# A change to a kernel

A Trainium2 kernel in raw Bass. Each change is traced through the code before it is run; then its result is given, and at the end why.

## The inputs

From the reference program:

~~~python
kernel_name = 'mk_vit_tower_d1_tok_img256_r4_b56edf'
~~~

The reference program's inputs, by name, type and shape:

~~~text
x: float32 [8, 64, 128, 64]
L0_tok_W: float32 [64, 1152]
L0_attn_w_qkv: float32 [64, 1536]
L0_attn_w_out: float32 [512, 64]
L0_attn_b_out: float32 [64]
L0_ffn_router_w1: float32 [64, 32]
L0_ffn_router_b1: float32 [32]
L0_ffn_router_w2: float32 [32, 6]
L0_ffn_router_b2: float32 [6]
L0_ffn_expert_w1: float32 [6, 64, 64]
L0_ffn_expert_b1: float32 [6, 64]
L0_ffn_expert_w2: float32 [6, 64, 64]
L0_ffn_expert_b2: float32 [6, 64]
L0_ffn_expert_w3: float32 [6, 64, 64]
L0_ffn_expert_b3: float32 [6, 64]
~~~

## The kernel

This version passes the check below. Parts that the changes do not touch are left out, as marked.

~~~python
from contextlib import ExitStack
import numpy as np
import concourse.bass as bass
from concourse import mybir
F32 = mybir.dt.float32
F32R = mybir.dt.float32r
ALU = mybir.AluOpType
ACT = mybir.ActivationFunctionType
AX = mybir.AxisListType
B, C, T, V = 8, 64, 128, 64
PATCH, STRIDE = 16, 8
NP = (T + STRIDE - PATCH) // STRIDE + 1
# ... lines 13 to 15 left out
P = 128
NT = TOK // P
CH = 512
NK = CH // P
H = 8
E = 6
PAIRS = E // 2
UNITS = PAIRS * 2
RH = 32
# ... lines 25 to 27 left out
WROWS = 32
# ... lines 29 to 38 left out
def value(n):
    return n.register * n.scale + n.offset if isinstance(n, Count) else n
# ... lines 41 to 64 left out
def build(nc, x, wfold, w_qkv, wqT, w_out, b_out, rw1, rb1, rw2, rb2, w1, b1, w2, b2, w3, b3,
          fold, ident, sel, lower, halves, out):
    with ExitStack() as ctx:
        def sb(name, shape, dt=F32):
            return ctx.enter_context(nc.sbuf_tensor(name, shape, dt))
        def sem(name):
            return ctx.enter_context(nc.semaphore(name))
        bank = [ctx.enter_context(nc.psum_tensor(f"bank{n}", [P, CH], F32)) for n in range(8)]
        hturn_ps, u_ps, y_ps = bank[0], bank[1], bank[2]
        xturn_ps = bank[0:2]
        wturn_ps, tok_ps = bank[3], bank[3]
# ... lines 76 to 83 stand in the diff
        tap = sb("tap", [P, 2, 4, D])
        ident_sb = sb("ident_sb", [P, P])
        wkv = sb("wkv", [P, 2 * H, D])
        wkv_h = sb("wkv_h", [P, 2 * H, D], F32R)
# ... lines 88 to 98 left out
        w2_sb = sb("w2_sb", [P, PAIRS, P])
# ... lines 100 to 110 left out
        rb1_sb = sb("rb1_sb", [RH, 1])
# ... lines 112 to 114 left out
        sel_r = sb("sel_r", [2 * WROWS, PAIRS * P], F32R)
# ... lines 116 to 118 left out
        hT = sb("hT", [P, CH])
# ... lines 120 to 123 left out
        xnT = sb("xnT", [P, 2 * CH], F32R)
# ... lines 125 to 131 left out
        moment = sb("moment", [P, CH])
# ... lines 133 to 135 left out
        h2 = sb("h2", [P, NT, D])
        h2_keep = sb("h2_keep", [P, NT, D])
        f_tok = sb("f_tok", [P, NT, D])
        f_split = sb("f_split", [P, NT, 2 * D], F32R)
        fT = sb("fT", [P, 2 * CH], F32R)
        rhid = sb("rhid", [RH, 2 * CH])
        rt = {n: sb("rt_" + n, [P, NT, E]) for n in ("logit", "shifted", "exp", "prob", "rank",
                                                     "chosen", "shifted2", "exp2", "kept", "weight")}
        rs = {n: sb("rs_" + n, [P, NT]) for n in ("max", "sum", "rsum", "pmax", "sum2", "rsum2")}
        above = sb("above", [P, NT, E, E])
        equal = sb("equal", [P, NT, E, E])
        before = sb("before", [P, NT, E, E])
        outrank = sb("outrank", [P, NT, E, E])
# ... lines 149 to 155 stand in the diff
        lnst = {s: {n: sb(f"ln{s}_{n}", [P, NT] + ([6] if n == "stats" else []))
                    for n in ("stats", "diff", "m2", "diff2", "var", "std", "rstd", "mean")}
                for s in "ab"}
        centred = sb("centred", [P, NT, D])
# ... lines 160 to 174 left out
        tok_done = sem("tok_done")
        hT_ready = sem("hT_ready")
        h_turned = sem("h_turned")
# ... lines 178 to 181 left out
        xn_turned = sem("xn_turned")
        xnT_ready = sem("xnT_ready")
# ... lines 184 to 197 left out
        h2_ready = sem("h2_ready")
        h2_kept = sem("h2_kept")
        lnb = sem("lnb")
        lnb_std = sem("lnb_std")
        f_turned = sem("f_turned")
        fT_ready = sem("fT_ready")
        rh_done = sem("rh_done")
        rh_ready = sem("rh_ready")
        logits_done = sem("logits_done")
        route = sem("route")
        route_exp = sem("route_exp")
# ... lines 209 to 211 left out
        hid1_ready = sem("hid1_ready")
        z2_done = sem("z2_done")
        wb_done = sem("wb_done")
        hid2_ready = sem("hid2_ready")
        hidw_ready = sem("hidw_ready")
        z3_done = sem("z3_done")
        outT_ready = sem("outT_ready")
        out_turned = sem("out_turned")
        out_ready = sem("out_ready")
        out_stored = sem("out_stored")
        LN_VAR = NT + 5
        LN_NORMED = NT + 9
        LN_STEPS = LN_NORMED + 2
        ROUTE_STEPS = 20
        def wait(eng, s, count):
            if isinstance(count, Count) or count > 0:
                eng.wait_ge(s, value(count))
# ... lines 229 to 242 left out
        def _(sp):
            def load_x(b):
                b = value(b)
                for j in range(2):
                    src = x[b, :, :, :].rearrange("c (m q) v -> c m (q v)", q=STRIDE)
# ... lines 248 to 259 left out
            for j in range(2):
                for half in range(2):
                    first = half * STRIDE + 4 * j
# ... lines 263 to 265 left out
            def step(i, do_t, do_a, do_b, do_c, more=True):
# ... lines 267 to 269 left out
                if do_c:
                    sp.wait_ge(out_ready, value(i))
                    for a in range(2):
                        dst = out[value(i - 1)].rearrange("(v c a k) o -> a v c (k o)", c=2, a=2, k=NK)
# ... lines 274 to 285 left out
            sp.wait_ge(out_stored, 2 * 16 * B)
        @block.tensor
        def _(pe):
# ... lines 289 to 293 left out
            for kv in range(2):
                for q in range(4):
                    last = pe.transpose(f_ps[2][:, (kv * 4 + q) * D:(kv * 4 + q + 1) * D],
                                        wkv[0:D, kv * H + 2 * q:kv * H + 2 * q + 2, :],
                                        ident_sb[0:D, 0:D])
            last.then_inc(prep_turned, 1)
            pe.wait_ge(prep_act, 1)
            for h in range(H):
                r = slice(64 * (h % 2), 64 * (h % 2) + 64)
                last = pe.matmul(bank[0][r, (h // 2) * D:(h // 2 + 1) * D], wkvT[r, 0, h // 2, :],
                                 wqT_sb[r, h // 2, :], start=True, stop=True)
            last.then_inc(prep_mul, 1)
            for h in range(H):
                r = slice(64 * (h % 2), 64 * (h % 2) + 64)
                for copy in range(2):
                    col = (h // 2) * D
                    last = pe.matmul(bank[1 + h % 2][64 * copy:64 * copy + 64, col:col + D],
                                     wkvT[r, 1, h // 2, :], wo_sb[r, h // 2, :],
                                     start=True, stop=True)
            last.then_inc(prep_mul, 1)
# ... lines 314 to 316 left out
            def tokens(b, part):
                if part == 0:
                    pe.wait_ge(x_loaded, value(160 * b + 160))
                for n in (2 * part, 2 * part + 1):
                    half, s = n // 4, n % 4
                    for c in range(2):
                        last = pe.matmul(tok_ps[64 * c:64 * c + 64, :], tap[:, half, s, :],
                                         xt[:, 8 * c + half:8 * c + half + 8, s, :],
                                         start=(n == 0), stop=(n == 7))
                if part == 3:
                    last.then_inc(tok_done, 1)
            def scaled_products(b):
                pe.wait_ge(moment_copied, value(b + 1))
                pe.wait_ge(squared, value(2 * NT * b + 2 * NT))
                for h in range(H):
                    last = pe.matmul(u_ps[64 * (h % 2):64 * (h % 2) + 64, (h // 2) * D:(h // 2 + 1) * D],
                                     moment[:, h * D:(h + 1) * D], vo[:, h % 2, h // 2, :],
                                     start=True, stop=True)
                last.then_inc(u_done, 1)
            def gate_matrix(b):
                pe.wait_ge(u_copied, value(b + 1))
                for q in range(4):
                    last = pe.matmul(g_ps[:, 0:D], qkT[:, q].rearrange("p c i -> p (c i)"),
                                     u_sb[:, q, :], start=(q == 0), stop=(q == 3))
                last.then_inc(g_done, 1)
            def attention(b):
                pe.wait_ge(g_split, value(2 * b + 2))
                for n in range(NT):
                    for g in (g_h, g_l):
                        last = pe.matmul(y_ps[:, group(n) * D:(group(n) + 1) * D],
                                         xnT[:, n * P:(n + 1) * P], g[:, :],
                                         start=(g is g_h), stop=(g is g_l))
# ... lines 349 to 354 stand in the diff
                    for k in range(NK):
                        last = pe.transpose(hturn_ps[:, k * P:(k + 1) * P], hT[:, k * P:(k + 1) * P],
# ... lines 357 to 370 stand in the diff
                        wait(pe, outT_ready, c)
                    else:
                        pe.wait_ge(hid1_ready, value(UNITS * c + u - 2))
                    for w in (w1_h, w1_l):
                        last = pe.matmul(f_ps[u % 3][:, :], w[:, pair * P:(pair + 1) * P],
# ... lines 376 to 395 stand in the diff
                        pe.matmul(z3_ps[:, :], b3_st[:, :], wT[:, :], start=True, stop=False)
                    pe.wait_ge(hidw_ready, value(UNITS * c + 2 * pair + 2))
                    for ch in range(2):
                        pe.matmul(z3_ps[64 * ch:64 * ch + 64, :], w3_sb[:, pair, :],
                                  hidw[(2 * pair + ch) % 4][:, :], start=False,
# ... lines 401 to 408 stand in the diff
                    pe.wait_ge(lnb, value(LN_STEPS * b + LN_STEPS))
                    if do_c:
                        pe.wait_ge(wT_ready, value(c + 1))
                    for ch in range(2):
                        for k in range(NK):
                            last = pe.transpose(fturn_ps[ch][:, k * P:(k + 1) * P],
                                                f_split[:, group(ch * NK + k), :].bitcast(F32),
                                                ident_sb[:, :])
                        last.then_inc(f_turned, 1)
                def router_hidden():
                    pe.wait_ge(fT_ready, value(2 * b + 2))
                    for ch in range(2):
                        for w in (rw1_h, rw1_l):
                            last = pe.matmul(rh_ps[ch][:, :], w[:, :], fT[:, ch * CH:(ch + 1) * CH],
                                             start=(w is rw1_h), stop=(w is rw1_l))
                        last.then_inc(rh_done, 1)
                def logits():
                    pe.wait_ge(rh_ready, value(2 * b + 2))
                    for n in range(NT):
                        last = pe.matmul(logit_ps[:, group(n) * 8:group(n) * 8 + E],
                                         rhid[:, n * P:(n + 1) * P], rw2_sb[:, :], start=True, stop=True)
                    last.then_inc(logits_done, 1)
                def turn_xn():
                    pe.wait_ge(lna, value(LN_STEPS * a + LN_STEPS))
                    if do_b:
                        pe.wait_ge(u_copied, value(b + 1))
                    for ch in range(2):
                        for k in range(NK):
                            last = pe.transpose(xturn_ps[ch][:, k * P:(k + 1) * P],
                                                xn_split[:, group(ch * NK + k), :].bitcast(F32),
                                                ident_sb[:, :])
                        last.then_inc(xn_turned, 1)
                def keys(n):
                    for half in range(2):
                        m = 2 * n + half
                        if m == 0:
                            pe.wait_ge(xnT_ready, value(2 * a + 2))
                        elif m == 2:
                            if do_b:
                                pe.wait_ge(h2_ready, value(b + 1))
                        elif m >= 3:
                            pe.wait_ge(squared, value(2 * NT * a + m - 2))
                        for w in (wkv_h, wkv_l):
                            last = pe.matmul(bank[m % 3][:, :], xnT[:, n * P:(n + 1) * P],
                                             w[:, half * H:(half + 1) * H, :],
                                             start=(w is wkv_h), stop=(w is wkv_l))
                        last.then_inc(kv_done, 1)
                def moments(n, a=a):
                    if n == 0:
                        if do_b:
                            pe.wait_ge(route, value(ROUTE_STEPS * b + 1))
                    pe.wait_ge(scaled_ready, value(NT * a + n + 2))
                    for tile in (n, n + 1):
# ... lines 462 to 467 stand in the diff
                    turn_weights()
                    first(0)
                if do_b:
                    moments(NT - 2, b)
                if do_c:
                    first(1)
                if do_b:
                    scaled_products(b)
                if do_c:
                    first(2)
                if do_b:
                    gate_matrix(b)
                if do_c:
                    first(3)
                    first(4)
                if do_b:
# ... lines 484 to 542 stand in the diff
        @block.scalar
        def _(act):
            for dst, src in (
                (ident_sb[:, :], ident),
# ... lines 547 to 555 left out
                (rb1_sb[:, :], rb1), (rw2_sb[:, :], rw2), (rb2_bc[:, :], rb2.partition_broadcast(P)),
                (sel_sb[:, :], sel), (lower_bc[:, :], lower.partition_broadcast(P)),
                (halves_sb[:, :], halves),
            ):
                act.dma_start(dst, src).then_inc(weights_loaded, 16)
            act.wait_ge(zeroed, 3)
            for q in range(2):
                act.dma_start(w2_sb[64 * q:64 * q + 64, :, 64 * q:64 * q + 64],
                              w2.rearrange("(p q) h f -> q h p f", q=2)[q]).then_inc(patched, 16)
                act.dma_start(rw1_sb[64 * q:64 * q + 64, 0:RH], rw1).then_inc(patched, 16)
# ... lines 566 to 568 left out
            for n in range(2):
                act.wait_ge(taps_mul, n + 1)
                nc.scalar.activation(taps_sb[:, n * CH:(n + 1) * CH], f_ps[n][0:PATCH * CG, :],
                                     ACT.Copy).then_inc(taps_copied, 1)
            act.wait_ge(prep_turned, 1)
            nc.scalar.activation(wkvT[:, :, :, :], f_ps[2][:, :].rearrange(
                "p (a q j) -> p a q j", a=2, q=4), ACT.Copy).then_inc(prep_act, 1)
            act.wait_ge(prep_mul, 2)
            nc.scalar.activation(qkT[:, :, :, :], bank[0][:, 0:4 * D].rearrange("p (q i) -> p q i", q=4)
                                 .unsqueeze(2).broadcast_to([P, 4, 2, D]), ACT.Copy,
                                 scale=1.0 / TOK).then_inc(prep_act, 1)
            for n in range(2):
                nc.scalar.activation(vo[:, n], bank[1 + n][:, 0:4 * D].rearrange(
# ... lines 582 to 587 stand in the diff
                        act.wait_ge(kv_done, value(2 * NT * a + m + 1))
                        if half == 0:
                            wait(act, reduced, NT * a + n - 3)
                        nc.scalar.activation(squares[n % 4][:, half * H:(half + 1) * H, :],
                                             bank[m % 3][:, :].rearrange("p (h d) -> p h d", d=D),
                                             ACT.Square).then_inc(squared, 1)
                def std(n):
# ... lines 595 to 610 stand in the diff
                if do_a:
                    act.wait_ge(h_turned, value(a + 1))
                    wait(act, bias_added, a)
                    wait(act, lna, LN_STEPS * a)
                    nc.scalar.activation(h_tok[:, :, :], hturn_ps[:, :].rearrange("p (g o) -> p g o", o=D),
                                         ACT.Copy).then_inc(h_ready, 1)
                if do_c:
# ... lines 618 to 629 stand in the diff
                    wait(act, g_done, b)
                    nc.scalar.activation(u_sb[:, :, :], u_ps[:, 0:4 * D].rearrange(
                        "p (q o) -> p q o", q=4), ACT.Copy).then_inc(u_copied, 1)
# ... lines 633 to 710 stand in the diff
            nc.gpsimd.memset(w2_sb[:, :, :], 0.0).then_inc(zeroed, 1)
            nc.gpsimd.memset(rw1_sb[:, :], 0.0).then_inc(zeroed, 1)
            nc.gpsimd.memset(b3_sb[:, :], 0.0).then_inc(zeroed, 1)
            pool.wait_ge(weights_loaded, 16 * 17)
            def step(i, do_t, do_a, do_b, do_c):
                a = i + 1
                if do_a:
                    pool.wait_ge(h_ready, value(a + 1))
                    wait(pool, h2_ready, a)
                    nc.gpsimd.tensor_tensor(h_bias[:, :, :], h_tok[:, :, :],
                                            bout_bc[:, :].unsqueeze(1).broadcast_to([P, NT, D]),
                                            ALU.add).then_inc(bias_added, 1)
                    for n in range(NT):
                        pool.wait_ge(rstd_ready, value((NT * a + 2 * (n // 2) + 2)))
                        wait(pool, moment_done, NT * a + n - 3)
# ... lines 726 to 732 left out
        def _(dve):
# ... lines 734 to 738 left out
            vec.tensor_reduce(wmean[:, :], wkv[:, :, :], AX.X, ALU.add, negate=True).then_inc(prep, 1)
            dve.wait_ge(prep, 2)
            vec.scalar_tensor_tensor(wkv[:, :, :], wmean[:, :].unsqueeze(2).broadcast_to([P, 2 * H, D]),
                                     1.0 / D, wkv[:, :, :], ALU.mult, ALU.add).then_inc(prep, 1)
# ... lines 743 to 748 left out
            vec.tensor_copy(sel_r[:, :], sel_sb[:, :]).then_inc(prep, 1)
# ... lines 750 to 760 left out
            for q in range(2):
                r = slice(WROWS * q, WROWS * (q + 1))
                vec.scalar_tensor_tensor(b3_st[r, D * q:D * (q + 1)], b3_l[r, :], halves_sb[r, 1:2],
                                         b3_hm[r, :], ALU.mult, ALU.add).then_inc(prep, 1)
# ... lines 765 to 767 left out
            def norm_stats(src, st, chain, base):
                for g in range(NT):
                    vec.bn_stats(st["stats"][:, g, :], src[:, g, :]).then_inc(chain, 1)
# ... lines 771 to 773 left out
                vec.tensor_tensor(st["m2"][:, :], s[:, :, 2], s[:, :, 5], ALU.add).then_inc(chain, 1)
# ... lines 775 to 778 left out
                vec.tensor_tensor(st["var"][:, :], st["m2"][:, :], st["diff2"][:, :], ALU.add).then_inc(chain, 1)
                dve.wait_ge(chain, value(base + NT + 4))
                vec.tensor_scalar(st["var"][:, :], st["var"][:, :], 1.0 / D, EPS, ALU.mult,
                                  ALU.add).then_inc(chain, 1)
# ... lines 783 to 787 left out
            def norm(dst, split, st, chain, base, std_sem, std_count):
                dve.wait_ge(std_sem, value(std_count))
                vec.reciprocal(st["rstd"][:, :], st["std"][:, :]).then_inc(chain, 1)
                dve.wait_ge(chain, value(base + NT + 8))
                vec.tensor_tensor(dst[:, :, :], centred[:, :, :], bcast_d(st["rstd"][:, :]),
                                  ALU.mult).then_inc(chain, 1)
                dve.wait_ge(chain, value(base + LN_NORMED))
                vec.tensor_copy(split[:, :, 0:D], dst[:, :, :]).then_inc(chain, 1)
# ... lines 796 to 798 left out
            def routing(b, part):
                base = ROUTE_STEPS * b
                done = [(0, 3, 14)[part]]
                def then(ins):
                    ins.then_inc(route, 1)
                    done[0] += 1
                def settle():
                    dve.wait_ge(route, value(base + done[0]))
                if part == 0:
                    dve.wait_ge(logits_done, value(b + 1))
# ... lines 809 to 814 left out
                    then(vec.tensor_tensor(rt["shifted"][:, :, :], rt["logit"][:, :, :], bcast_e(rs["max"][:, :]),
                                           ALU.subtract))
                elif part == 1:
                    dve.wait_ge(route_exp, value(2 * b + 1))
# ... lines 819 to 834 left out
                    then(vec.tensor_tensor(outrank[:, :, :, :], above[:, :, :, :], before[:, :, :, :], ALU.add))
                    settle()
                    then(vec.tensor_reduce(rt["rank"][:, :, :], outrank[:, :, :, :], AX.X, ALU.add))
                    settle()
                    then(vec.tensor_scalar(rt["chosen"][:, :, :], rt["rank"][:, :, :], 1.5, None, ALU.is_lt))
                    then(vec.tensor_tensor(rt["shifted2"][:, :, :], rt["prob"][:, :, :], bcast_e(rs["pmax"][:, :]),
                                           ALU.subtract))
                else:
                    dve.wait_ge(route_exp, value(2 * b + 2))
                    then(vec.tensor_tensor(rt["kept"][:, :, :], rt["exp2"][:, :, :], rt["chosen"][:, :, :],
                                           ALU.mult))
                    settle()
                    then(vec.tensor_reduce(rs["sum2"][:, :], rt["kept"][:, :, :], AX.X, ALU.add))
# ... lines 848 to 850 left out
                    then(vec.tensor_tensor(rt["weight"][:, :, :], rt["kept"][:, :, :], bcast_e(rs["rsum2"][:, :]),
# ... lines 852 to 854 left out
                    twice = rt["weight"][:, :, :].unsqueeze(2).broadcast_to([P, NT, 2, E])
                    then(vec.tensor_copy(parts[:, :, :, 0, :], twice))
                    settle()
                    then(vec.tensor_tensor(parts[:, :, :, 1, :], twice, parts[:, :, :, 0, :].bitcast(F32),
                                           ALU.subtract))
# ... lines 860 to 865 stand in the diff
                                      ALU.add).then_inc(reduced, 1)
                def vars_of(n):
                    dve.wait_ge(reduced, value(NT * a + n + 2))
                    vec.tensor_scalar(variance[:, n:n + 2, :], sumsq[:, n:n + 2, :], 1.0 / D, EPS,
                                      ALU.mult, ALU.add).then_inc(varred, 1)
                    dve.wait_ge(varred, value(NT * a + n + 1))
                    vec.tensor_tensor(varprod[:, n:n + 2, :], variance[:, n:n + 2, 0:H],
                                      variance[:, n:n + 2, H:2 * H], ALU.mult).then_inc(varred, 1)
                def rstd(n):
                    dve.wait_ge(std_ready, value((NT // 2) * a + n // 2 + 1))
                    vec.reciprocal(rstd_kv[:, n:n + 2, :], stdprod[:, n:n + 2, :]).then_inc(rstd_ready, 2)
                def weigh(u):
# ... lines 878 to 885 stand in the diff
                if do_b:
                    dve.wait_ge(g_done, value(b + 1))
                    wait(dve, y_done, b)
                    vec.tensor_copy(g_h[:, :], g_ps[:, 0:D]).then_inc(g_split, 1)
# ... lines 890 to 892 left out
                if do_a:
                    wait(dve, moment_done, NT * a)
                    wait(dve, scaled_ready, NT * a)
                    norm(xn, xn_split, lnst["a"], lna, LN_STEPS * a, lna_std, a + 1)
                if do_b:
                    dve.wait_ge(y_done, value(b + 1))
                    dve.wait_ge(bias_added, value(b + 1))
                    wait(dve, h2_kept, b)
                    vec.tensor_tensor(h2[:, :, :], y_ps[:, :].rearrange("p (g o) -> p g o", o=D),
                                      h_bias[:, :, :], ALU.add).then_inc(h2_ready, 1)
                    dve.wait_ge(h2_ready, value(b + 1))
                    norm_stats(h2, lnst["b"], lnb, LN_STEPS * b)
                if do_c:
                    weigh(0)
                if do_b:
                    wait(dve, f_turned, 2 * b)
# ... lines 909 to 958 stand in the diff
        "w1", "b1", "w2", "b2", "w3", "b3", "fold", "ident", "sel", "lower", "halves")
def kernel(**inputs):
    import concourse.bacc as bacc
# ... lines 962 to 964 left out
    laid = {
# ... lines 966 to 972 left out
        "rb1": g["L0_ffn_router_b1"].reshape(RH, 1),
# ... lines 974 to 993 left out
~~~

## The check

Each version is built for the chip and then run in the instruction-level simulator with its race detector on. The run must end, and the outputs must be finite and agree with the reference within bounds. A version can fail by a data race, a semaphore race, a deadlock, NaN or inf, wrong values, a read of memory that it has not written, or a refusal by the build. The simulator fills memory that was never written with NaN and refuses most reads of bytes that still belong to an earlier tile. The race detector takes semaphore waits and drains, with what follows from them, as order. Queue order serves between TensorE's matmuls and transposes, except in the row-tile case below; on another engine it does not order a compute instruction's write after an earlier compute instruction's read, whatever the distance. It also counts as data races, when nothing orders them, two engines on one PSUM bank and 32-partition quadrant, reads included; two matmuls from different row tiles of one tiling mode into one bank and quadrant; and two Pool instructions in which different Q7 cores both read or both write the same 16 partitions, the cores being counted from each operand's start partition. A wait on an engine's compute instruction covers its earlier compute instructions. Most reads of SBUF or PSUM bytes last written under another tensor's name are refused, padding included.

## Change 1, to the kernel above

~~~diff
--- before.py
+++ after.py
@@ -76,8 +76,13 @@
         g_ps, logit_ps, moment_ps = bank[4], bank[4], bank[4]
         fturn_ps = rh_ps = [bank[4], bank[3]]
         f_ps = bank[5:8]
-        z2_ps, wb_ps, z3_ps = f_ps
-        outturn_ps = wb_ps
+        z3_ps = bank[7]
+        def z2_ps(u, drain):
+            return bank[0] if drain and u % 2 else bank[5]
+        def wb_ps(u, drain):
+            return bank[1] if drain and u % 2 else bank[6]
+        def outturn_ps(drain):
+            return bank[2] if drain else bank[6]
         fold_sb = sb("fold_sb", [FOLD_K, PATCH * CG])
         wfold_sb = sb("wfold_sb", [FOLD_K, 1024])
         taps_sb = sb("taps_sb", [PATCH * CG, 1024])
@@ -149,7 +154,7 @@
         wsplit = sb("wsplit", [P, NT, WROWS], F32R)
         wT = sb("wT", [2 * WROWS, CH], F32R)
         hid1 = [sb(f"hid1_{u}", [P, CH]) for u in range(UNITS)]
-        hid2 = [sb(f"hid2_{n}", [P, CH]) for n in range(2)]
+        hid2 = [sb(f"hid2_{u}", [P, CH]) for u in range(UNITS)]
         hidw = [sb(f"hidw_{n}", [P, CH]) for n in range(4)]
         outT = sb("outT", [P, CH])
         out_sb = sb("out_sb", [P, 2, NK, D])
@@ -349,6 +354,7 @@
                 last.then_inc(y_done, 1)
             def step(i, do_t, do_a, do_b, do_c):
                 t, a, b, c = i + 2, i + 1, i, i - 1
+                drain = not do_t and not do_a
                 def turn_h():
                     pe.wait_ge(hT_ready, value(a + 1))
                     wait(pe, squared, 2 * NT * a)
@@ -357,14 +363,18 @@
                                             ident_sb[:, :])
                     last.then_inc(h_turned, 1)
                 def turn_weights():
+                    if not do_b:
+                        pe.wait_ge(route, ROUTE_STEPS * B)
                     for k in range(NK):
                         last = pe.transpose(wturn_ps[0:2 * WROWS, k * P:(k + 1) * P],
                                             wsplit[:, 2 * k:2 * k + 2, :].bitcast(F32), ident_sb[:, :])
                     last.then_inc(w_turned, 1)
-                def first(u):
+                def first(u, c=c):
                     pair, ch = u // 2, u % 2
                     if u == 0:
                         wait(pe, hid2_ready, UNITS * c)
+                    elif u == 1 and drain and c == b:
+                        pe.wait_ge(hidw_ready, UNITS * c)
                     elif u == 1:
                         wait(pe, out_ready, c)
                     elif u == 2:
@@ -376,20 +386,24 @@
                                          fT[:, ch * CH:(ch + 1) * CH],
                                          start=(w is w1_h), stop=(w is w1_l))
                     last.then_inc(z1_done, 1)
-                def second(u):
+                def second(u, c=c):
+                    if u < 2:
+                        pe.wait_ge(hid1_ready, value(UNITS * c + 4))
+                    if drain:
+                        pe.wait_ge(hid2_ready, UNITS * c + max(u - 1, 0))
+                    elif u > 0:
+                        pe.wait_ge(hid2_ready, value(UNITS * c + u))
+                    pe.matmul(z2_ps(u, drain)[:, :], w2_sb[:, u // 2, :], hid1[u][:, :],
+                              start=True, stop=True).then_inc(z2_done, 1)
+                def spread(u):
                     pair, ch = u // 2, u % 2
                     if u == 0:
                         pe.wait_ge(hid1_ready, value(UNITS * c + 5))
-                    else:
-                        pe.wait_ge(hid2_ready, value(UNITS * c + u))
-                    pe.matmul(z2_ps[:, :], w2_sb[:, pair, :], hid1[u][:, :],
-                              start=True, stop=True).then_inc(z2_done, 1)
-                    if u == 0:
                         pe.wait_ge(wT_ready, value(c + 1))
                     else:
-                        pe.wait_ge(hidw_ready, value(UNITS * c + u))
+                        pe.wait_ge(hidw_ready, value(UNITS * c + (u - 1 if drain else u)))
                     r = slice(WROWS * ch, WROWS * ch + 2 * E)
-                    pe.matmul(wb_ps[:, :], sel_r[r, pair * P:(pair + 1) * P], wT[r, :],
+                    pe.matmul(wb_ps(u, drain)[:, :], sel_r[r, pair * P:(pair + 1) * P], wT[r, :],
                               start=True, stop=True).then_inc(wb_done, 1)
                 def third(pair):
                     if pair == 0:
@@ -401,8 +415,11 @@
                                   stop=(pair == PAIRS - 1)).then_inc(z3_done, 1)
                 def turn_out():
                     pe.wait_ge(outT_ready, value(c + 1))
+                    if drain:
+                        pe.wait_ge(h2_ready, B)
+                        pe.wait_ge(out_ready, c)
                     for k in range(NK):
-                        last = pe.transpose(outturn_ps[:, k * P:(k + 1) * P], outT[:, k * P:(k + 1) * P],
+                        last = pe.transpose(outturn_ps(drain)[:, k * P:(k + 1) * P], outT[:, k * P:(k + 1) * P],
                                             ident_sb[:, :])
                     last.then_inc(out_turned, 1)
                 def turn_f():
@@ -462,6 +479,18 @@
                         r = 64 * (tile % 2)
                         pe.matmul(moment_ps[r:r + 64, :], xn[:, group(tile), :], scaled[tile % 4][:, :, :],
                                   start=(n == 0), stop=(n == NT - 2)).then_inc(moment_done, 1)
+                if not do_a and do_t:
+                    for part in range(4):
+                        tokens(t, part)
+                    return
+                if not do_a and not do_b:
+                    turn_weights()
+                    for u in range(UNITS):
+                        spread(u)
+                        if u % 2:
+                            third(u // 2)
+                    turn_out()
+                    return
                 if do_a:
                     turn_h()
                 if do_c:
@@ -484,59 +513,78 @@
                     attention(b)
                 if do_c:
                     first(5)
-                if do_a:
-                    turn_xn()
+                if drain:
+                    for u in range(4):
+                        second(u)
+                        spread(u)
+                    third(0)
+                    turn_f()
+                    second(4)
+                    spread(4)
+                    second(5)
+                    spread(5)
+                    router_hidden()
+                    third(1)
+                    logits()
+                    third(2)
+                    first(0, b)
+                    first(1, b)
+                    turn_out()
+                    for u in range(2, UNITS):
+                        first(u, b)
+                    for u in range(UNITS):
+                        second(u, b)
+                    return
+                turn_xn()
                 if do_c:
                     second(0)
+                    spread(0)
+                keys(0)
+                if do_c:
                     second(1)
-                if do_a:
-                    keys(0)
-                    keys(1)
+                    spread(1)
+                keys(1)
                 if do_c:
                     second(2)
+                    spread(2)
                 if do_b:
                     turn_f()
-                if do_a:
-                    keys(2)
+                keys(2)
                 if do_c:
                     third(0)
                 if do_b:
                     router_hidden()
-                if do_a:
-                    keys(3)
+                keys(3)
                 if do_c:
                     second(3)
+                    spread(3)
                 if do_b:
                     logits()
+                    pe.wait_ge(rh_ready, value(2 * b + 2))
                 if do_t:
-                    if do_b:
-                        pe.wait_ge(rh_ready, value(2 * b + 2))
                     tokens(t, 0)
-                if do_a:
-                    keys(4)
+                keys(4)
                 if do_c:
                     third(1)
                     second(4)
+                    spread(4)
                 if do_t:
                     tokens(t, 1)
-                if do_a:
-                    keys(5)
-                    moments(0)
+                keys(5)
+                moments(0)
                 if do_t:
                     tokens(t, 2)
                 if do_c:
                     second(5)
-                if do_a:
-                    keys(6)
+                    spread(5)
+                keys(6)
                 if do_t:
                     tokens(t, 3)
-                if do_a:
-                    keys(7)
-                    moments(2)
+                keys(7)
                 if do_c:
                     third(2)
-                if do_a:
-                    moments(4)
+                moments(2)
+                moments(4)
                 if do_c:
                     turn_out()
             steps(pe, step)
@@ -582,6 +630,7 @@
                     "p (q o) -> p q o", q=4), ACT.Copy).then_inc(prep_act, 1)
             def step(i, do_t, do_a, do_b, do_c):
                 t, a, b, c = i + 2, i + 1, i, i - 1
+                drain = not do_t and not do_a
                 def square(n):
                     for half in range(2):
                         m = 2 * n + half
@@ -595,16 +644,43 @@
                     act.wait_ge(varred, value(NT * a + n + 2))
                     nc.scalar.activation(stdprod[:, n:n + 2, :], varprod[:, n:n + 2, :],
                                          ACT.Sqrt).then_inc(std_ready, 1)
-                def relu1(u):
+                def relu1(u, c=c):
                     act.wait_ge(z1_done, value(UNITS * c + u + 1))
                     wait(act, z2_done, UNITS * (c - 1) + u + 1)
                     nc.scalar.activation(hid1[u][:, :], f_ps[u % 3][:, :], ACT.Relu,
                                          bias=b1_sb[:, u // 2:u // 2 + 1]).then_inc(hid1_ready, 1)
-                def relu2(u):
+                def relu2(u, c=c):
                     act.wait_ge(z2_done, value(UNITS * c + u + 1))
-                    wait(act, hidw_ready, UNITS * c + u - 1)
-                    nc.scalar.activation(hid2[u % 2][:, :], z2_ps[:, :], ACT.Relu,
+                    wait(act, hidw_ready, UNITS * (c - 1) + u + 1)
+                    nc.scalar.activation(hid2[u][:, :], z2_ps(u, drain)[:, :], ACT.Relu,
                                          bias=b2_sb[:, u // 2:u // 2 + 1]).then_inc(hid2_ready, 1)
+                def keep_h2():
+                    wait(act, out_ready, c)
+                    nc.scalar.activation(h2_keep[:, :, :], h2[:, :, :], ACT.Copy).then_inc(h2_kept, 1)
+                def router_exp(count, dst, src):
+                    act.wait_ge(route, value(ROUTE_STEPS * b + count))
+                    nc.scalar.activation(rt[dst][:, :, :], rt[src][:, :, :], ACT.Exp).then_inc(route_exp, 1)
+                def copy_f():
+                    for ch in range(2):
+                        act.wait_ge(f_turned, value(2 * b + ch + 1))
+                        nc.scalar.activation(fT[:, ch * CH:(ch + 1) * CH], fturn_ps[ch][:, :],
+                                             ACT.Copy).then_inc(fT_ready, 1)
+                def router_relu():
+                    for ch in range(2):
+                        act.wait_ge(rh_done, value(2 * b + ch + 1))
+                        wait(act, logits_done, b)
+                        nc.scalar.activation(rhid[:, ch * CH:(ch + 1) * CH], rh_ps[ch][0:RH, :], ACT.Relu,
+                                             bias=rb1_sb[:, 0:1]).then_inc(rh_ready, 1)
+                def copy_out():
+                    act.wait_ge(z3_done, value(UNITS * c + UNITS))
+                    wait(act, out_turned, c)
+                    nc.scalar.activation(outT[:, :], z3_ps[:, :], ACT.Copy).then_inc(outT_ready, 1)
+                def copy_tokens():
+                    act.wait_ge(tok_done, value(t + 1))
+                    wait(act, h_turned, t)
+                    nc.scalar.activation(hT[:, :].rearrange("p (k a v) -> p a k v", k=NK, a=2),
+                                         tok_ps[:, :].rearrange("p (a k v) -> p a k v", k=NK, a=2),
+                                         ACT.Copy).then_inc(hT_ready, 1)
                 def norm_std(chain, count, st, ready):
                     act.wait_ge(chain, value(count + LN_VAR))
                     nc.scalar.activation(st["std"][:, :], st["var"][:, :], ACT.Sqrt).then_inc(ready, 1)
@@ -618,12 +694,13 @@
                     act.wait_ge(w_turned, value(c + 1))
                     wait(act, z3_done, UNITS * c)
                     nc.scalar.activation(wT[:, :], wturn_ps[0:2 * WROWS, :], ACT.Copy).then_inc(wT_ready, 1)
+                if do_c and do_b:
                     relu1(0)
                 if do_b:
                     act.wait_ge(moment_done, value(NT * b + NT))
                     wait(act, u_done, b)
                     nc.scalar.activation(moment[:, :], moment_ps[:, :], ACT.Copy).then_inc(moment_copied, 1)
-                if do_c:
+                if do_c and do_b:
                     relu1(1)
                 if do_b:
                     act.wait_ge(u_done, value(b + 1))
@@ -633,78 +710,78 @@
                 if do_a:
                     norm_std(lna, LN_STEPS * a, lnst["a"], lna_std)
                 if do_c:
-                    wait(act, out_ready, c)
-                    nc.scalar.activation(h2_keep[:, :, :], h2[:, :, :], ACT.Copy).then_inc(h2_kept, 1)
+                    keep_h2()
+                if do_c and not do_a and not do_b:
+                    copy_out()
+                    return
+                if do_t and not do_a:
+                    copy_tokens()
+                    return
+                if do_c:
                     for u in range(2, 6):
                         relu1(u)
-                if do_a:
-                    for ch in range(2):
-                        act.wait_ge(xn_turned, value(2 * a + ch + 1))
-                        nc.scalar.activation(xnT[:, ch * CH:(ch + 1) * CH], xturn_ps[ch][:, :],
-                                             ACT.Copy).then_inc(xnT_ready, 1)
-                if do_b:
-                    norm_std(lnb, LN_STEPS * b, lnst["b"], lnb_std)
-                if do_c:
+                if drain:
                     relu2(0)
                     relu2(1)
-                if do_a:
-                    square(0)
-                    square(1)
-                if do_c:
+                    norm_std(lnb, LN_STEPS * b, lnst["b"], lnb_std)
                     relu2(2)
-                if do_b:
-                    for ch in range(2):
-                        act.wait_ge(f_turned, value(2 * b + ch + 1))
-                        nc.scalar.activation(fT[:, ch * CH:(ch + 1) * CH], fturn_ps[ch][:, :],
-                                             ACT.Copy).then_inc(fT_ready, 1)
-                if do_a:
-                    square(2)
-                    std(0)
-                if do_b:
-                    for ch in range(2):
-                        act.wait_ge(rh_done, value(2 * b + ch + 1))
-                        wait(act, logits_done, b)
-                        nc.scalar.activation(rhid[:, ch * CH:(ch + 1) * CH], rh_ps[ch][0:RH, :], ACT.Relu,
-                                             bias=rb1_sb[:, 0:1]).then_inc(rh_ready, 1)
-                if do_a:
-                    square(3)
-                if do_c:
                     relu2(3)
-                if do_a:
-                    std(2)
-                if do_b:
-                    act.wait_ge(route, value(ROUTE_STEPS * b + 3))
-                    nc.scalar.activation(rt["exp"][:, :, :], rt["shifted"][:, :, :],
-                                         ACT.Exp).then_inc(route_exp, 1)
-                if do_a:
-                    square(4)
-                if do_b:
-                    act.wait_ge(route, value(ROUTE_STEPS * b + 14))
-                    nc.scalar.activation(rt["exp2"][:, :, :], rt["shifted2"][:, :, :],
-                                         ACT.Exp).then_inc(route_exp, 1)
-                if do_c:
+                    copy_f()
                     relu2(4)
-                if do_a:
-                    square(5)
-                if do_c:
                     relu2(5)
-                if do_a:
-                    square(6)
-                    std(4)
+                    router_relu()
+                    router_exp(3, "exp", "shifted")
+                    copy_out()
+                    for u in range(3):
+                        relu1(u, b)
+                    router_exp(14, "exp2", "shifted2")
+                    for u in range(3, UNITS):
+                        relu1(u, b)
+                    for u in range(UNITS):
+                        relu2(u, b)
+                    return
+                for ch in range(2):
+                    act.wait_ge(xn_turned, value(2 * a + ch + 1))
+                    nc.scalar.activation(xnT[:, ch * CH:(ch + 1) * CH], xturn_ps[ch][:, :],
+                                         ACT.Copy).then_inc(xnT_ready, 1)
+                if do_c:
+                    relu2(0)
+                if do_b:
+                    norm_std(lnb, LN_STEPS * b, lnst["b"], lnb_std)
+                square(0)
+                if do_c:
+                    relu2(1)
+                square(1)
+                if do_c:
+                    relu2(2)
+                if do_b:
+                    copy_f()
+                square(2)
+                std(0)
+                if do_b:
+                    router_relu()
+                square(3)
+                if do_c:
+                    relu2(3)
+                std(2)
+                if do_b:
+                    router_exp(3, "exp", "shifted")
+                square(4)
+                if do_c:
+                    relu2(4)
+                if do_b:
+                    router_exp(14, "exp2", "shifted2")
+                square(5)
+                if do_c:
+                    relu2(5)
+                square(6)
+                std(4)
                 if do_t:
-                    act.wait_ge(tok_done, value(t + 1))
-                    wait(act, h_turned, t)
-                    nc.scalar.activation(hT[:, :].rearrange("p (k a v) -> p a k v", k=NK, a=2),
-                                         tok_ps[:, :].rearrange("p (a k v) -> p a k v", k=NK, a=2),
-                                         ACT.Copy).then_inc(hT_ready, 1)
-                if do_a:
-                    square(7)
-                if do_c:
-                    act.wait_ge(z3_done, value(UNITS * c + UNITS))
-                    wait(act, out_turned, c)
-                    nc.scalar.activation(outT[:, :], z3_ps[:, :], ACT.Copy).then_inc(outT_ready, 1)
-                if do_a:
-                    std(6)
+                    copy_tokens()
+                square(7)
+                if do_c:
+                    copy_out()
+                std(6)
             steps(act, step)
         @block.gpsimd
         def _(pool):
@@ -860,6 +937,7 @@
                     assert done[0] == ROUTE_STEPS
             def step(i, do_t, do_a, do_b, do_c):
                 a, b, c = i + 1, i, i - 1
+                drain = not do_t and not do_a
                 def reduce(n):
                     dve.wait_ge(squared, value(2 * NT * a + 2 * n + 2))
                     vec.tensor_reduce(sumsq[:, n, :], squares[n % 4][:, :, :], AX.X,
@@ -878,8 +956,16 @@
                     dve.wait_ge(hid2_ready, value(UNITS * c + u + 1))
                     dve.wait_ge(wb_done, value(UNITS * c + u + 1))
                     wait(dve, z3_done, UNITS * c + u - 3)
-                    vec.tensor_tensor(hidw[u % 4][:, :], hid2[u % 2][:, :], wb_ps[:, :],
+                    vec.tensor_tensor(hidw[u % 4][:, :], hid2[u][:, :], wb_ps(u, drain)[:, :],
                                       ALU.mult).then_inc(hidw_ready, 1)
+                def output():
+                    dve.wait_ge(out_turned, value(c + 1))
+                    dve.wait_ge(h2_kept, value(c + 1))
+                    wait(dve, out_stored, 32 * c)
+                    vec.tensor_tensor(out_sb[:, :, :, :].rearrange("p c k o -> p k c o"),
+                                      outturn_ps(drain)[:, :].rearrange("p (k c o) -> p k c o", k=NK, c=2),
+                                      h2_keep[:, :, :].rearrange("p (k c) o -> p k c o", c=2),
+                                      ALU.add).then_inc(out_ready, 1)
                 if do_a:
                     dve.wait_ge(h_ready, value(a + 1))
                     norm_stats(h_tok, lnst["a"], lna, LN_STEPS * a)
@@ -909,50 +995,50 @@
                     norm(f_tok, f_split, lnst["b"], lnb, LN_STEPS * b, lnb_std, b + 1)
                 if do_c:
                     weigh(1)
-                if do_a:
-                    reduce(0)
+                if not do_a:
+                    if do_c:
+                        for u in range(2, UNITS):
+                            weigh(u)
+                    if do_b:
+                        routing(b, 0)
+                        routing(b, 1)
+                        output()
+                        routing(b, 2)
+                    elif do_c:
+                        output()
+                    return
+                reduce(0)
                 if do_c:
                     weigh(2)
-                if do_a:
-                    reduce(1)
-                    vars_of(0)
-                    reduce(2)
-                    rstd(0)
-                    reduce(3)
-                    vars_of(2)
+                reduce(1)
+                vars_of(0)
+                reduce(2)
+                rstd(0)
+                reduce(3)
+                vars_of(2)
                 if do_c:
                     weigh(3)
-                if do_a:
-                    rstd(2)
+                rstd(2)
                 if do_b:
                     routing(b, 0)
-                if do_a:
-                    reduce(4)
+                reduce(4)
                 if do_b:
                     routing(b, 1)
                 if do_c:
                     weigh(4)
-                if do_a:
-                    reduce(5)
-                    vars_of(4)
+                reduce(5)
+                vars_of(4)
                 if do_b:
                     routing(b, 2)
                 if do_c:
                     weigh(5)
-                if do_a:
-                    reduce(6)
-                    rstd(4)
-                    reduce(7)
-                    vars_of(6)
-                    rstd(6)
-                if do_c:
-                    dve.wait_ge(out_turned, value(c + 1))
-                    dve.wait_ge(h2_kept, value(c + 1))
-                    wait(dve, out_stored, 32 * c)
-                    vec.tensor_tensor(out_sb[:, :, :, :].rearrange("p c k o -> p k c o"),
-                                      outturn_ps[:, :].rearrange("p (k c o) -> p k c o", k=NK, c=2),
-                                      h2_keep[:, :, :].rearrange("p (k c) o -> p k c o", c=2),
-                                      ALU.add).then_inc(out_ready, 1)
+                reduce(6)
+                rstd(4)
+                reduce(7)
+                vars_of(6)
+                rstd(6)
+                if do_c:
+                    output()
             steps(dve, step)
 PREP_STEPS = 17
 _INS = ("x", "wfold", "w_qkv", "wqT", "w_out", "b_out", "rw1", "rb1", "rw2", "rb2",
~~~

### Trace

1. The hunks in order.
- Banks: `z2_ps` and `wb_ps` become functions. With `drain` and odd u they give bank[0] and bank[1], otherwise bank[5] and bank[6]. `outturn_ps` gives bank[2] in drain, otherwise bank[6]. `z3_ps` stays bank[7].
- SBUF: `hid2` grows from 2 to 6 buffers.
- PE helpers: `turn_weights` gains a `route` wait. `first` and `second` take c. `second` is split into `second` and `spread`. `turn_out` gains two waits.
- PE schedule: early returns for i=-2 and i=8, a drain body for i=7, and a reordered normal body.
- ACT: helpers are named, `relu2` has new buffers and a new wait, and three branches return early.
- DVE: `weigh` and `output` use the new operands, and `not do_a` returns early.

2. Steps. With B=8, the flags follow t=i+2, a=i+1, b=i, c=i-1. At i=-2 there is only t; at i=-1, t and a; at i=0, t, a and b. From 1 to 5 all are set; at 6, a, b and c; at 7, b and c; at 8, only c. So `drain` holds at 7 and 8. The body of `steps` is left out. Each early return keeps the work its flags ask for: i=-2 runs four `tokens` parts and `copy_tokens`, and i=8 runs the c tail.

3. `hid2`. Can `relu2(u)` overwrite a buffer still being read? It waits for `hidw_ready` at `UNITS * (c - 1) + u + 1`, which is `weigh(u)` of the previous image. For image 7, u=0 that is 37, the first `weigh` of image 6, which read hid2[0]. The growth is 4 x 2 KiB = 8 KiB per partition. The total cannot be formed, since many allocations are left out. The overwrite suspicion closes on that wait.

4. Normal step, `second`/`spread`. `second(0)` needs hid1[0] and bank 5 free of `relu1(3)`; `hid1_ready` 6c+4 gives both. `second(5)` names no count for hid1[5], but `hid2_ready` 6c+5 is an ACT increment after `relu1(5)`, so the wait covers it. `spread(u)` waits for `hidw_ready` 6c+u, so bank 6 has been read and the previous row tile's matmul (ch alternates rows 0 and 32) is finished.

5. Normal step, deadlock? PE runs second/spread 0, keys 0, second/spread 1, keys 1. ACT runs relu2(0), norm_std, square 0, relu2(1), square 1. DVE finishes `norm_stats` of h2 before `weigh(0)`, so norm_std is fed. keys(1), m=3, needs one `squared`, from square 0, which precedes relu2(1). `spread(2)` needs `weigh(1)`, fed by relu2(1) and spread(1).
In the middle, relu2(3) follows square(3), and second(3) follows keys(3). `router_exp(3)` needs logits, issued after spread(3), which needs only weigh(2).
Later, keys(5) m=11 needs 9 squares, and square(4) comes after `router_exp(3)`, whose inputs are already issued. relu2(4) now precedes `router_exp(14)`; second(4) precedes keys(5), so it is available. keys(7) m=15 needs 13, from square(6), after relu2(5), fed by second(5) before keys(6). No cycle.

6. `third(2)` now precedes `moments(2)`. It needs weigh(5), which follows `routing(b, 2)` and precedes reduce(6). routing 2 needs exp2, and weigh(5) needs relu2(5). Neither needs `moments(2)` or `moments(4)`. `turn_out` writes bank 6 after `third(2)` has waited for all six hidw reads.
The next step's `turn_weights` reads wsplit. `moments(4)` waits for scaled tile 5, thus rstd(4), which DVE issues after `routing(b, 2)`; the order remains.

7. i=7, the borrowed banks for image 6. Bank 0: its last keys were image 7's, and `scaled_products` waited for `squared` at 16·7+16=128. Bank 1 held `u_ps`; `gate_matrix` waited for `u_copied` 8. Bank 2 held `y_ps`; `turn_out` waits for `h2_ready` 8. All three readers are done before the first borrowed write.

8. i=7, two-bank rotation. `second` waits for `hid2_ready` at 36, 36, 37, 38, 39, 40. For u=2 on bank 5, 37 is relu2(0); for u=3 on bank 0, 38 is relu2(1). The same pattern holds to u=5, 40 being relu2(3). `spread(1)` waits for `hidw_ready` 36 and uses fresh bank 1; spread(2) waits 37 for bank 6; spread(5) waits 40, weigh(3), for bank 1. Even units keep row tile 0 on bank 6 and odd units row tile 32 on bank 1, so no two row tiles meet in a bank. hid1[5] is covered by ACT order, relu1(5) preceding relu2(0).
Does `third(0)`'s bias matmul into bank 7 meet relu1(5)'s read? second(3)'s wait for 38 already covers relu1(5).

9. i=7, progress. DVE: weigh(0), norm (needs norm_std, which ACT reaches after relu2(1)), weigh 1 to 5. weigh(4) needs `z3_done` 37, from third(0), issued before second(4). ACT copy_f follows relu2(3) and PE turn_f follows third(0), which needs only hidw 38. logits needs `rh_ready` 16, and router_relu follows relu2(5), fed by second(5). copy_out follows `router_exp(3)`, fed by logits and routing 0. PE reaches turn_out after first(0,b) and first(1,b), which need hid2 42 and hidw 42. `first(2, b)` needs `outT_ready` 7, now given. `router_exp(14)` needs routing 1, placed before `output()` on DVE. Everything proceeds.

10. i=7, image 7's first layer. first(0,b) on bank 5 waits 42, all relu2 of image 6. first(1,b) takes the `c == b` branch, hidw 42, so bank 6 is read out; `outturn_ps` is on bank 2 and does not matter there. first(2,b) on bank 7 follows copy_out's read. first(3..5,b) wait 43, 44, 45. relu1(u,b) waits for `z2_done` 37+u, so hid1[u] was consumed. fT was copied before, by `router_hidden`'s wait for `fT_ready` 16, and image 6's readers precede `turn_f`, on whose `f_turned` the copy waits.

11. i=7, image 7's `second`. u=0 waits hid1 46, which is relu1(3,b) off bank 5. u=1 on bank 0 waits hid2 42, relu2(5) of image 6. Later units wait 43 to 46. All have matching producers in ACT's final loop.

12. i=8. Does `turn_weights` read wsplit too early? `route` is awaited at 20·8=160, the end of `routing(b, 2)`. Bank 3 was last read by router_relu, covered by `rh_ready` 16 in logits. ACT overwrites wT after `z3_done` 42, and spreads of image 6 precede third(2) on PE. spread(0) waits hid1 47, so bank 6 is off relu1(4,b). spread(1) waits hidw 42, so bank 1 is off weigh(5) of image 6. third(0) on bank 7 is covered by second(5,b)'s hid2 46, behind relu1(5,b). Hidw slots 0 and 1 return for u=4 and 5 after `z3_done` 43 and 44, both from third(0).

13. Tail output. `turn_out` at i=8 waits for `out_ready` 7, the reader of bank 2 for image 6. `keep_h2` waits for the same count before overwriting h2_keep, and DVE waits for `h2_kept` 8 and `out_turned` 8. At i=7 DVE's h2 write is behind `h2_kept` 7. These accesses close too.

14. Operands. GpSimd gets no PSUM operand. ACT and DVE read banks 0, 1 and 2 in float32, and `weigh` has only one PSUM input, in line with the Trainium skill's PSUM page. Each new semaphore wait names a one-engine counter, so different increments cannot satisfy it. In drain, `c` is used as a plain number; the tail form of `steps` is left out.

15. Weighing. No fault found. The riskiest access is `spread(1)` of image 6 writing bank 1 with only hidw 36 as its own wait; `gate_matrix`'s `pe.wait_ge(u_copied, value(b + 1))` closes it. The next riskiest, the early wsplit read at i=8, closes on `pe.wait_ge(route, ROUTE_STEPS * B)`. The forecast is a pass, with the unseen `steps` and the SBUF total as residual risk.

Verdict before the run: it passes the check (chance of passing: 88 in 100).

### Result

The version passed the check.

## Why change 1 passed

A near version failed with a data race:

~~~text
RaceCondition: Single-core race (core 0)
READ(wsplit) without proper synchronization with prior op WRITE(wsplit) which is DVE instruction #713, but this READ is only synchronized with DVE instructions through #707.
Prior Instruction I-3335 : DVE TensorCopy wait:S[route]>=158 out=[dt.float32r@wsplit_set:[[256, 128], [32, 8], [12, 2], [1, 6]]] in=[dt.float32@rt_weight_set:[[48, 128], [6, 8], [0, 2], [1, 6]]]  update:S[route]++1
[cut]
~~~

From that version to this one:

~~~diff
--- before.py
+++ after.py
@@ -364,4 +364,6 @@
                     last.then_inc(h_turned, 1)
                 def turn_weights():
+                    if not do_b:
+                        pe.wait_ge(route, ROUTE_STEPS * B)
                     for k in range(NK):
                         last = pe.transpose(wturn_ps[0:2 * WROWS, k * P:(k + 1) * P],
~~~

The easiest place to break is `turn_weights()` at i=8, which transposes image 7's `wsplit`.

At i=7 DVE now issues all `weigh` calls, then `routing(b, 0)`, `routing(b, 1)`, `output()` and last `routing(b, 2)`. No other wait on PE before that read covers the last part. The final `hid2_ready` wait (46) follows `relu1(3, b)` on ACT, which is behind `router_exp(14, ...)`, so it reaches only route 154. `pe.wait_ge(route, ROUTE_STEPS * B)` asks for 160 and supplies the order.

The near version lacks exactly that wait. Its message blames the DVE TensorCopy waiting for route 158 = 140 + 18, the `parts` copy of image 7. PE was synchronized only through #707. Counting back from #713 over five routing instructions and `output()` likely makes #707 the `shifted2` subtraction, number 154.

Before the change, `weigh(5)` followed `routing(b, 2)` on DVE, and `third(2)`'s `hidw_ready` wait covered both. In ordinary steps `moments(4)` still does, through `scaled_ready` and `rstd(4)`.

The deciding rule comes from the check: the race detector takes semaphore waits and drains, with what follows from them, as order. The message confirms it.

On a chip. No chip run of this version is shown, and a pass in the simulator leaves that open.

The trace in hindsight. Step 12 decided it: route is awaited at 20·8=160 before `wsplit` is read. Step 6 rightly gave the ordinary steps' cover, through `moments(4)` and `rstd(4)`. Step 15 ranked the bank 1 write of `spread(1)` above the `wsplit` read; both close on the lines it names. Steps 2 and 14 lean on the left-out body of `steps`, and step 3 leaves the SBUF total open. The pass settles both for the simulator and build, along with the progress argued in steps 5 and 9.

To carry over. When a drain schedule moves one producer behind work whose semaphore used to cover it, follow the waits before each cross-step read back to the latest producer instruction they imply, and check that the final write lies within it.
